# A change to a kernel

A Trainium2 kernel in raw Bass. Each change is traced through the code before it is run; then its result is given, and at the end why.

## The inputs

From the reference program:

~~~python
kernel_name = 'mk_gnn_resnorm_d2_gnn_r8_31c97c'
~~~

The reference program's inputs, by name, type and shape:

~~~text
x: float32 [12500, 64]
src: int32 [400000]
dst: int32 [400000]
edge_attr_64: float32 [400000, 64]
L0_gnn_u: float32 [16, 64]
L0_gnn_W1: float32 [128, 64]
L0_gnn_b1: float32 [64]
L0_gnn_g1: float32 [64]
L0_gnn_be1: float32 [64]
L0_gnn_W2: float32 [128, 64]
L0_gnn_b2: float32 [64]
L0_gnn_g2: float32 [64]
L0_gnn_be2: float32 [64]
L1_gnn_W: float32 [64, 64]
L1_gnn_b: float32 [64]
L1_gnn_eps: float32 []
~~~

## The kernel

This version passes the check below. Parts that the changes do not touch are left out, as marked.

~~~python
import concourse.bass as bass
from concourse import mybir
from contextlib import ExitStack
class Chain:
    def __init__(self, engine, sem, base=0):
        self.engine, self.sem, self.base, self.n = engine, sem, base, 0
    def link(self, instruction):
        self.n += 1
        instruction.then_inc(self.sem, 1)
        self.engine.wait_ge(self.sem, self.base + self.n)
def reuse(engine, sem, n):
    if not (isinstance(n, int) and n == 0):
        engine.wait_ge(sem, n)
def loop_halves(engine, first, end, turn):
    rounds = (end - first) // 2
    with engine.Fori(0, rounds) as k:
        for u in (0, 1):
            turn(k * 2 + (first + u), (first + u) % 2, k + (first + u) // 2)
    for i in range(first + 2 * rounds, end):
        turn(i, i % 2, i // 2)
def gnn_kernel(nc, x, src, dst, edge, W1, b1, g1, be1, W2, b2, g2, be2, W3, b3, eps1, out):
# ... lines 22 to 26 left out
    AX = mybir.AxisListType.X
    ds = bass.ds
    P = 128
    NODES, D = x.shape
    EDGES = edge.shape[0]
    EPS = 1e-5
    TG = 5
    EG = TG * P
    S = 5
    G = EDGES // EG
    SB = G // S
    WIN = 48
    NW = -(-NODES // WIN)
    HC = TG * D
    NP = 125
# ... lines 42 to 44 left out
    PT = S * CT
    PIECES = NT // PT
    CHUNKS = NT // CT
    TABLE_POOL = 3 * NODES // 4
    assert EDGES == G * EG and G == SB * S and SB <= P and NODES == NP * NT and NT == PIECES * PT
    edge_v = edge.rearrange("(g p j) c -> g p j c", p=P, j=TG)
    src_v = src.rearrange("(sb n) -> sb n", sb=SB)
    dst_v = dst.rearrange("(sb n) -> sb n", sb=SB)
    first_v = dst.rearrange("(o g n) -> o g n", o=1, n=EG)[:, :, 0]
    x_v = x.rearrange("(p t) c -> p t c", p=NP)
    out_v = out.rearrange("(p t) c -> p (t c)", p=NP)
    h_dram = nc.dram_tensor("h_scratch", (G, P, HC), fp32, kind="Internal").ap()
    x1_dram = nc.dram_tensor("x1_scratch", (NODES, D), fp32, kind="Internal").ap()
    counts_dram = nc.dram_tensor("counts_scratch", (NODES,), fp32, kind="Internal").ap()
    shares_dram = nc.dram_tensor("shares_scratch", (NODES,), fp32, kind="Internal").ap()
    x1_v = x1_dram.rearrange("(p t) c -> p (t c)", p=NP)
    def col(v):
        return v.rearrange("(a b) -> a b", b=1)
    ctx = ExitStack()
    with ctx:
        def sb(where, name, shape, dt=fp32):
            return where.enter_context(nc.sbuf_tensor(name, shape, dt))
        in_use = []
        def sem(name):
            in_use.append(nc.alloc_semaphore(name))
            return in_use[-1]
        def sems(name):
            return [sem(f"{name}{s}") for s in range(S)]
        def clear_semaphores():
            nc.clear_and_free_semaphores(list(in_use))
            nc.all_engine_barrier()
            in_use.clear()
        steps = ctx.enter_context(nc.semaphore("steps"))
# ... lines 78 to 84 stand in the diff
        src_idx = sb(ctx, "src_idx", [P, (SB + 1) * S * TG], int32)
        rel5 = sb(ctx, "rel5", [P, G, TG])
        base_all = sb(ctx, "base_all", [P, G])
        base_row = sb(ctx, "base_row", [1, SB, 8], int32)
        idx_ring = sb(ctx, "idx_ring", [P, S, TG], int32)
        ident = sb(ctx, "ident", [P, P])
        halves = sb(ctx, "halves", [P, P])
        window = sb(ctx, "window", [P, WIN])
        flag = sb(ctx, "flag", [1, 1], int32)
        W1_sb = sb(ctx, "W1_sb", [2 * D, D])
        W2_sb = sb(ctx, "W2_sb", [2 * D, D])
        W3T = sb(ctx, "W3T", [2 * D, D])
        b1c = sb(ctx, "b1c", [P, 1])
        g1c = sb(ctx, "g1c", [P, 1])
        be1c = sb(ctx, "be1c", [P, 1])
        b2c = sb(ctx, "b2c", [D, 1])
        g2c = sb(ctx, "g2c", [D, 1])
        be2c = sb(ctx, "be2c", [D, 1])
        b3c = sb(ctx, "b3c", [D, 1])
        eps_c = sb(ctx, "eps_c", [P, 1])
        scale1 = sb(ctx, "scale1", [P, D])
        shift1 = sb(ctx, "shift1", [P, D])
        b1_row = sb(ctx, "b1_row", [P, D])
        scale2 = sb(ctx, "scale2", [D, 1])
        shift2 = sb(ctx, "shift2", [D, 1])
        epsP = sb(ctx, "epsP", [P, 1])
        PS = ctx.enter_context(nc.psum_tensor("PS", [P, 8, 512], fp32))
        def banks(first, n, parts, cols):
            return PS[0:parts, first:first + n, :].rearrange("p b c -> p (b c)")[:, 0:cols]
        x3 = x_nodes[:, :].rearrange("p (t c) -> p t c", c=D)
        table_t = table[:, 0:NODES].rearrange("f (p t) -> f t p", t=NT)
        idx_flat = idx_ring[:, :, :].rearrange("p s j -> p (s j)")
        window_regs = [nc.vector.alloc_register(f"window_reg{s}") for s in range(S)]
        def load_windows(dve, i):
            dve.load(window_regs, base_row[0:1, ds(i, 1), 0:S].rearrange("o a q -> o (a q)"))
        def windows_of_turn(dve):
            return [dve.snap(reg, min_val=0, max_val=NODES - 1) for reg in window_regs]
        def index_tiles(rows):
            return rows[:, :].bitcast(fp32).rearrange("sb (q p j) -> sb q j p", q=S, j=TG)
        def turn_indices(pe, n, q, tiles, put):
            for j in range(TG):
                to = banks(2 * (n % 2), 2, P, TG * P)[:, j * P:j * P + SB]
                last = nc.tensor.transpose(to, tiles[:, q, j, :], ident[0:SB, 0:SB])
            last.then_inc(put, 1)
        def take_indices(n, q, to):
            put = banks(2 * (n % 2), 2, P, TG * P).rearrange("p (j c) -> p j c", j=TG)
            return nc.vector.tensor_copy(to.rearrange("p (sb q j) -> p q j sb", q=S, j=TG)[:, q, :, :],
                                         put[:, :, 0:SB])
# ... lines 133 to 137 left out
        with ExitStack() as here:
            dst_rows = sb(here, "dst_rows", [SB, S * EG], int32)
            base_in = sb(here, "base_in", [1, G], int32)
            base_f = sb(here, "base_f", [1, G])
# ... lines 142 to 144 left out
            with ExitStack() as prep:
                src_rows = sb(prep, "src_rows", [SB, S * EG], int32)
                iota_i = sb(prep, "iota_i", [P, WIN], int32)
# ... lines 148 to 155 left out
                with nc.Block() as block:
# ... lines 157 to 173 left out
                    def _(pool):
# ... lines 175 to 186 left out
                        nc.gpsimd.tensor_copy(window[:, :], iota_i[:, :]).then_inc(s_const, 1)
# ... lines 188 to 197 left out
                    def _(dve):
# ... lines 199 to 204 left out
                        for q in range(S):
                            dve.wait_ge(pieces_put, q + 1)
                            take_indices(q, q, src_idx[:, 0:G * TG]).then_inc(pieces_taken, 1)
# ... lines 208 to 226 left out
            hot = sb(here, "hot_a", [P, S, TG, WIN], bf16)
# ... lines 228 to 237 left out
            hot_ready = sems("a_hot_ready")
            count_added = sem("count_added")
            e_loaded = sems("e_loaded")
            gathered = gathered_x
            rows_done = sems("rows_done")
# ... lines 243 to 245 left out
            h_ready = sems("h_ready")
            h_stored = sems("h_stored")
# ... lines 248 to 250 left out
            idx_ready = sems("idx_ready")
# ... lines 252 to 258 left out
            with nc.Block() as block:
                @block.sync
                def _(sp):
                    def turn(i):
                        for s in range(S):
                            reuse(sp, rows_done[s], i)
                            sp.dma_start(Z[:, s, :, D:2 * D], edge_v[i * S + s]).then_inc(e_loaded[s], 16)
# ... lines 266 to 270 left out
                def _(pool):
                    def turn(i):
                        for s in range(S):
                            reuse(pool, idx_ready[s], i)
                            reuse(pool, rows_done[s], i)
                            carry_wait(pool)
                            for j in range(TG):
                                nc.gpsimd.indirect_dma_start(
                                    out=Z[:, s, j, 0:D], out_offset=None, in_=x,
                                    in_offset=bass.IndirectOffsetOnAxis(ap=idx_ring[:, s, j:j + 1], axis=0)
                                ).then_inc(gathered[s], 16)
# ... lines 282 to 285 left out
                def _(pe):
# ... lines 287 to 292 left out
                    for c in range(0, G, 512):
                        n = min(512, G - c)
                        last = nc.tensor.matmul(PS[:, 4 + c // 512, 0:n], ones_row[:, :],
                                                base_f[0:1, c:c + n], start=True, stop=True)
                    last.then_inc(base_put, 1)
# ... lines 298 to 304 left out
                    def turn(i):
                        for s in range(S):
# ... lines 307 to 309 left out
                            pe.wait_ge(e_loaded[s], i * 16 + 16)
                            pe.wait_ge(gathered[s], i * (16 * TG) + 16 * TG)
                            for j in range(TG):
                                last = nc.tensor.transpose(banks(rows_at, 2, P, EG)[:, j * P:(j + 1) * P],
                                                           Z[:, s, j, :], ident[:, :])
                            last.then_inc(rows_done[s], 1)
# ... lines 316 to 318 left out
                            for half in (0, 1):
# ... lines 320 to 322 left out
                                last = nc.tensor.matmul(h[lo:lo + D, 2 * P:HC], W1_sb[:, :],
                                                        ZT[:, 4 * P + lo:4 * P + lo + D], start=True, stop=True)
                            pe.wait_ge(hot_ready[s], i + 1)
                            for j in range(TG):
                                last = nc.tensor.matmul(PS[0:D, 4 + s % 2, HC:HC + WIN], ones_bf[:, :], hot[:, s, j, :],
                                                        start=(j == 0), stop=(j == TG - 1))
                            last.then_inc(ht_put, 1)
# ... lines 330 to 335 left out
                            for j in range(TG):
                                for lo in (0, D):
                                    last = nc.tensor.matmul(PS[lo:lo + D, 6 + s % 2, j * D:(j + 1) * D],
                                                            ZT[:, j * P + lo:j * P + lo + D], W1_sb[:, :],
                                                            start=True, stop=True)
                            last.then_inc(h_put, 1)
# ... lines 342 to 344 left out
                    pe.wait_ge(count_added, G)
# ... lines 346 to 355 left out
                def _(act):
# ... lines 357 to 360 left out
                    def turn(i):
                        for s in range(S):
                            act.wait_ge(rows_done[s], i + 1)
                            reuse(act, h_put, i * S + s)
                            act.activation(ZT[:, :], banks(2 * (s % 2), 2, P, EG), ACT.Copy).then_inc(zt_taken, 1)
                            if s > 0:
                                store(i, s - 1)
                            elif not isinstance(i, int):
                                store(i - 1, S - 1)
# ... lines 370 to 375 left out
                    for s in range(S):
                        act.wait_ge(h_stored[s], 16 * SB)
                @block.vector
                def _(dve):
# ... lines 380 to 387 left out
                    for q in range(S):
                        dve.wait_ge(dst_put, q + 1)
                        take_indices(q, q, rel5[:, :, :].rearrange("p g j -> p (g j)")).then_inc(dst_taken, 1)
# ... lines 391 to 401 left out
                    nc.vector.tensor_tensor(bad[:, :], most[:, :], least[:, :], ALU.add).then_inc(bad_ready, 1)
                    for c in (0, D):
                        last = nc.vector.tensor_tensor(halves[:, c:c + D], ident[:, 0:D], ident[:, D:P], ALU.add)
# ... lines 405 to 412 left out
                    def turn(i):
                        load_windows(dve, i)
                        firsts = windows_of_turn(dve)
                        for s in range(S):
                            g = i * S + s
                            nc.vector.tensor_tensor(
                                hot[:, s, :, :], window[:, :].unsqueeze(1).to_broadcast([P, TG, WIN]),
                                rel5[:, ds(g, 1), :].rearrange("p a t -> p (a t)").unsqueeze(2)
                                .to_broadcast([P, TG, WIN]), ALU.is_equal).then_inc(hot_ready[s], 1)
                            dve.wait_ge(ht_put, g + 1)
                            nc.vector.bn_stats(stats[:, ds(i * (6 * S) + 6 * s, 6)],
                                               PS[:, 4 + s % 2, 0:HC]).then_inc(stats_done, 1)
# ... lines 425 to 454 left out
                    for n, one in enumerate((scale_col, shift_col)):
                        last = nc.vector.tensor_scalar(spread[:, n, :], ident[0:D, 0:D], one[0:D, :], None, ALU.mult)
# ... lines 457 to 461 left out
        def pass_b(here):
            h_turns = sb(here, "h_turns", [P, 2, S, HC])
            normed = sb(here, "normed", [P, 2, S * TG, D])
            hot = sb(here, "hot", [P, 2, S * TG, WIN])
            msg = sb(here, "msg", [P, S, TG, D])
# ... lines 467 to 470 left out
            hot_ready = sem("hot_ready")
            shifted = sem("shifted")
            msg_ready = sem("msg_ready")
            summed = sem("summed")
            added = sem("added")
# ... lines 476 to 479 left out
            with nc.Block() as block:
                @block.sync
                def _(sp):
                    def turn(i, half, n):
                        if not isinstance(i, int) or i >= 2:
                            sp.wait_ge(scaled, (i - 1) * len(SCALE_STEPS))
                        sp.dma_start(h_turns[:, half, :, :], h_dram[ds(i * S, S)].rearrange("g p c -> p g c")
                                     ).then_inc(h_loaded[half], 16)
# ... lines 488 to 492 left out
                    def turn(i, half, n):
                        for s in range(S):
                            pool.wait_ge(scaled, count_of(i, s, SCALE_STEPS))
                            rows = normed[:, half, tiles_of(s), :]
                            nc.gpsimd.tensor_tensor(rows, rows, shift1[:, :].unsqueeze(1).to_broadcast([P, TG, D]),
                                                    ALU.add).then_inc(shifted, 1)
# ... lines 499 to 502 left out
                    def turn(i, half, n):
                        for s in range(S):
                            act.wait_ge(shifted, i * S + s + 1)
                            if not isinstance(i, int) or i >= 1:
                                act.wait_ge(summed, i * S + (s + 1 - S))
                            act.activation(msg[:, s, :, :], normed[:, half, tiles_of(s), :], ACT.Silu
                                           ).then_inc(msg_ready, 1)
# ... lines 510 to 512 left out
                def _(pe):
                    def turn(i, half, n):
                        for s in range(S):
                            pe.wait_ge(hot_ready, count_of(i, s, HOT_STEPS))
                            pe.wait_ge(msg_ready, i * S + s + 1)
                            if not isinstance(i, int) or i >= 1:
                                pe.wait_ge(added, i * S + (s + 2 - S))
                            for j in range(TG):
                                last = nc.tensor.matmul(PS[D:P, s, 0:WIN], msg[:, s, j, :], hot[:, half, s * TG + j, :],
                                                        start=(j == 0), stop=(j == TG - 1))
                            last.then_inc(summed, 1)
# ... lines 524 to 526 left out
                def _(dve):
                    def one_hot(i, half, a, b):
                        nc.vector.tensor_tensor(
                            hot[:, half, a * TG:b * TG, :],
                            window[:, :].unsqueeze(1).to_broadcast([P, (b - a) * TG, WIN]),
                            rel5[:, ds(i * S + a, b - a), :].rearrange("p g t -> p (g t)").unsqueeze(2)
                            .to_broadcast([P, (b - a) * TG, WIN]), ALU.is_equal).then_inc(hot_ready, 1)
# ... lines 534 to 538 left out
                    def add(i, s, first):
                        dve.wait_ge(summed, i * S + s + 1)
                        dve.wait_ge(added, i * S + s + 1)
                        nc.vector.tensor_tensor(table[D:P, ds(first, WIN)], table[D:P, ds(first, WIN)],
                                                PS[D:P, s, 0:WIN], ALU.add).then_inc(added, 1)
                    def turn(i, half, n):
                        firsts = windows_of_turn(dve)
                        dve.wait_ge(h_loaded[half], n * 16 + 16)
                        for s, (a, b) in enumerate(SCALE_STEPS):
                            add(i - 1, s, firsts[s])
                            scale(half, a, b)
                        for s, (a, b) in enumerate(HOT_STEPS, len(SCALE_STEPS)):
                            if s == S - 1:
                                load_windows(dve, i)
                            add(i - 1, s, firsts[s])
                            one_hot(i, half, a, b)
# ... lines 555 to 574 left out
        with ExitStack() as here:
            h_slot = sb(here, "h_slot", [P, TG, D])
            msg = sb(here, "msg_g", [P, TG, 2 * D])
            hot = sb(here, "hot_g", [P, TG, WIN])
# ... lines 579 to 581 left out
            msg_ready = sem("gb_msg_ready")
            hot_ready = sem("gb_hot_ready")
            summed = sem("gb_summed")
            added = sem("gb_added")
# ... lines 586 to 588 left out
            with nc.Block() as block:
                @block.sync
                def _(sp):
                    with sp.If(sp.value_load(flag[0:1, 0:1], min_val=0, max_val=1) > 0):
                        with sp.Fori(0, G) as g:
                            sp.wait_ge(msg_ready, g + 1)
                            sp.dma_start(h_slot[:, :, :].rearrange("p t c -> p (t c)"), h_dram[g]).then_inc(h_in, 16)
                @block.scalar
                def _(act):
                    with act.If(act.value_load(flag[0:1, 0:1], min_val=0, max_val=1) > 0):
                        act.sem_inc(msg_ready, 1)
                        with act.Fori(0, G) as g:
                            act.wait_ge(normed, g + 1)
                            act.wait_ge(added, g * NW + 1)
                            act.activation(msg[:, :, D:2 * D], h_slot[:, :, :], ACT.Silu).then_inc(msg_ready, 1)
                @block.tensor
                def _(pe):
                    with pe.If(pe.value_load(flag[0:1, 0:1], min_val=0, max_val=1) > 0):
                        pe.wait_ge(ones_set, 1)
                        pe.sem_inc(summed, 1)
                        with pe.Fori(0, G) as g:
                            pe.wait_ge(msg_ready, g + 2)
                            carry_wait(pe)
                            with pe.Fori(0, NW) as w:
                                pe.wait_ge(hot_ready, g * NW + w + 1)
                                pe.wait_ge(added, g * NW + w + 1)
                                for j in range(TG):
                                    last = nc.tensor.matmul(PS[:, 1, 0:WIN], msg[:, j, :], hot[:, j, :],
                                                            start=(j == 0), stop=(j == TG - 1))
                                last.then_inc(summed, 1)
                @block.vector
                def _(dve):
                    with dve.If(dve.value_load(flag[0:1, 0:1], min_val=0, max_val=1) > 0):
                        nc.vector.memset(msg[:, :, 0:D], 1.0).then_inc(ones_set, 1)
                        dve.sem_inc(added, 1)
                        dve.sem_inc(moved_on, 1)
                        with dve.Fori(0, G) as g:
# ... lines 626 to 630 left out
                            nc.vector.tensor_tensor(
                                h_slot[:, :, :], h_slot[:, :, :],
                                shift1[:, :].unsqueeze(1).to_broadcast([P, TG, D]), ALU.add).then_inc(normed, 1)
# ... lines 634 to 637 left out
                            with dve.Fori(0, NW) as w:
                                dve.wait_ge(summed, g * NW + w + 1)
                                dve.wait_ge(moved_on, g * NW + w + 1)
                                nc.vector.tensor_tensor(
                                    hot[:, :, :], window[:, :].unsqueeze(1).to_broadcast([P, TG, WIN]),
                                    cur[:, 0, :].unsqueeze(2).to_broadcast([P, TG, WIN]),
                                    ALU.is_equal).then_inc(hot_ready, 1)
                                dve.wait_ge(hot_ready, g * NW + w + 1)
                                nc.vector.tensor_scalar(cur[:, 0, :], cur[:, 0, :], -float(WIN), None,
                                                        ALU.add).then_inc(moved_on, 1)
                                dve.wait_ge(summed, g * NW + w + 2)
                                dve.wait_ge(added, g * NW + w + 1)
                                nc.vector.tensor_tensor(table[:, ds(w * WIN, WIN)], table[:, ds(w * WIN, WIN)],
                                                        PS[:, 1, 0:WIN], ALU.add).then_inc(added, 1)
# ... lines 652 to 655 left out
        def norm_vector(dve, turned, sm, square, mean, var):
            def moment(i):
                dve.wait_ge(sm["squared"], i + 1)
                carry_wait(dve)
                nc.vector.reduce_sum(var[:, ds(i * PT, PT)], square[:, :, :], AX).then_inc(sm["var_ready"], 1)
            def turn(i):
# ... lines 662 to 664 left out
                nc.vector.tensor_tensor(z, z, banks(0, 3, NP, PT * D).rearrange("p (t c) -> p t c", c=D),
                                        ALU.add).then_inc(sm["z_ready"], 1)
# ... lines 667 to 681 left out
        def norm_act(act, sm, square, var, activations):
            def squares(i):
# ... lines 684 to 686 left out
                act.activation(square[:, :, :], x3[:, ds(i * PT, PT), :], ACT.Square).then_inc(sm["squared"], 1)
# ... lines 688 to 697 left out
        def norm_turn_back(pe, i, s, sm, act_ring, act_ready, act_turned):
# ... lines 699 to 702 left out
            for t in range(CT):
                n = s * CT + t
                last = nc.tensor.transpose(banks(0, 3, NP, PT * D)[:, n * D:(n + 1) * D],
                                           act_ring[:, s, t * NP:(t + 1) * NP], ident[0:D, 0:D])
            last.then_inc(act_turned[s], 1)
        clear_semaphores()
        with ExitStack() as here:
# ... lines 710 to 722 left out
            x_loaded = sems("x_loaded")
            x_turned = sems("x_turned")
# ... lines 725 to 732 left out
            xT_ready = sems("xT_ready")
# ... lines 734 to 740 left out
            act_ready = sems("act_ready")
            act_turned = sems("act_turned")
            norm_n = norm_sems("norm_n")
            x1_ready = sems("x1_ready")
            x1_stored = [sems("x1_stored_a"), sems("x1_stored_b")]
            x1_turned = sems("x1_turned")
            x1T_ready = sems("x1T_ready")
# ... lines 748 to 754 left out
            with nc.Block() as block:
                @block.sync
                def _(sp):
                    def turn(i):
                        for s in range(S):
                            reuse(sp, x_turned[s], i)
                            sp.dma_start(x_ring[:, s, :, :], x_v[:, ds((i * S + s) * CT, CT), :]
                                         ).then_inc(x_loaded[s], 16)
# ... lines 763 to 765 left out
                    def turn(i, half, n):
                        for s in range(S):
                            sp.wait_ge(x1_ready[s], i + 1)
                            sp.dma_start(x1_v[:, ds((i * S + s) * (CT * D), CT * D)],
                                         x1_tiles(half, s, 0, CT).rearrange("p t c -> p (t c)")
                                         ).then_inc(x1_stored[half][s], 16)
# ... lines 772 to 777 left out
                def _(pool):
                    pool.dma_start(counts_dram.rearrange("(o n) -> o n", o=1), table[0:1, 0:NODES]).then_inc(counts_out, 16)
# ... lines 780 to 794 left out
                def _(pe):
                    def turn(i):
                        for s in range(S):
                            pe.wait_ge(x_loaded[s], i * 16 + 16)
                            reuse(pe, xT_ready[s], i * 2)
                            carry_wait(pe)
                            for u in range(2):
                                last = nc.tensor.transpose(PS[:, s, u * NP:(u + 1) * NP],
                                                           x_ring[:, s, 2 * u:2 * u + 2, :].rearrange("p t c -> p (t c)"),
                                                           ident[0:NP, 0:NP])
                            last.then_inc(x_turned[s], 1)
# ... lines 806 to 812 left out
                    def turn(i):
                        for s in range(S):
                            if not isinstance(i, int):
                                pe.wait_ge(h2_ready, (i - 1) * S + s + 1)
                            nc.tensor.matmul(PS[0:D, s, 0:CN].rearrange("f (t p) -> f t p", t=CT),
                                             W2_sb[:, :], table_t[:, ds((i * S + s) * CT, CT), :],
                                             start=True, stop=True).then_inc(h2_put, 1)
# ... lines 820 to 823 left out
                    def turn(i):
                        for s in range(S):
                            norm_turn_back(pe, i, s, norm_n, act_ring, act_ready, act_turned)
# ... lines 827 to 830 left out
                    def turn(i, half, n):
                        for s in range(S):
                            pe.wait_ge(x1_ready[s], i + 1)
                            reuse(pe, x1T_ready[s], i * 2)
                            carry_wait(pe)
                            for u in range(2):
                                last = nc.tensor.transpose(PS[:, s, u * NP:(u + 1) * NP],
                                                           x1_tiles(half, s, 2 * u, 2 * u + 2)
                                                           .rearrange("p t c -> p (t c)"), ident[0:NP, 0:NP])
                            last.then_inc(x1_turned[s], 1)
# ... lines 841 to 843 left out
                def _(act):
                    act.wait_ge(counts_out, 16)
                    def turn(i):
                        for s in range(S):
                            act.wait_ge(x_turned[s], i + 1)
                            carry_wait(act)
                            for odd in range(2):
                                act.activation(x_rows(i, s, odd), x_put(s, odd), ACT.Copy).then_inc(xT_ready[s], 1)
# ... lines 852 to 854 left out
                    def turn(i):
                        for s in range(S):
                            act.wait_ge(h2_put, i * S + s + 1)
                            carry_wait(act)
                            act.activation(table_t[0:D, ds((i * S + s) * CT, CT), :],
                                           PS[0:D, s, 0:CN].rearrange("f (t p) -> f t p", t=CT),
                                           ACT.Identity, bias=b2c[:, :]).then_inc(h2_ready, 1)
                    turn(0)
                    with act.Fori(1, PIECES) as i:
# ... lines 864 to 867 left out
                    def silu(i):
                        for s in range(S):
                            reuse(act, act_turned[s], i)
                            carry_wait(act)
                            act.activation(act_ring[:, s, :].rearrange("f (t p) -> f t p", t=CT),
                                           table_t[0:D, ds((i * S + s) * CT, CT), :], ACT.Silu,
                                           bias=shift2[:, :], scale=scale2[:, :]).then_inc(act_ready[s], 1)
                    norm_act(act, norm_n, square, var_z, silu)
                    def turn(i):
                        for s in range(S):
                            act.wait_ge(x1_turned[s], i + 1)
                            carry_wait(act)
                            for odd in range(1 if s in ODD_BY_DVE else 2):
                                act.activation(x_rows(i, s, odd), x_put(s, odd), ACT.Identity,
                                               scale=eps1c[odd * D:(odd + 1) * D, :]).then_inc(x1T_ready[s], 1)
                    turn(0)
                    with act.Fori(1, PIECES) as i:
                        turn(i)
                @block.vector
                def _(dve):
                    chain = Chain(dve, count_chain)
                    nc.vector.tensor_scalar(eps1c[:, :], eps_c[:, :], 1.0, None, ALU.add)
# ... lines 890 to 892 left out
                    for n in range(3):
                        sums = table[D:P, n * QUARTER:(n + 1) * QUARTER]
                        dve.wait_ge(shares_in[n], 16)
                        nc.vector.tensor_tensor(sums, sums, shares[D:P, n, :], ALU.mult).then_inc(means_done, 1)
                    def turn(i):
                        for s in range(S):
                            k = i * S + s
                            dve.wait_ge(h2_ready, k + 1)
                            nc.vector.bn_stats(stats[:, ds(k * 6, 6)], table_t[0:D, ds(k * CT, CT), :]
                                               ).then_inc(h2_stats, 1)
                    turn(0)
                    with dve.Fori(1, PIECES) as i:
                        turn(i)
                    dve.wait_ge(h2_stats, CHUNKS)
                    nc.vector.bn_aggr(moments[:, :], stats[:, :]).then_inc(var2_in, 1)
                    dve.wait_ge(root2, 1)
                    chain = Chain(dve, n_chain)
                    chain.link(nc.vector.reciprocal(root[:, :], root[:, :]))
                    chain.link(nc.vector.tensor_tensor(scale2[:, :], root[:, :], g2c[:, :], ALU.mult))
                    chain.link(nc.vector.tensor_tensor(root[:, :], moments[:, 0:1], scale2[:, :], ALU.mult))
                    nc.vector.tensor_tensor(shift2[:, :], be2c[:, :], root[:, :], ALU.subtract).then_inc(bn2_ready, 1)
                    norm_vector(dve, act_turned, norm_n, square, mean_z, var_z)
                    def turn(i, half, n):
                        for s in range(S):
                            tiles = ds((i * S + s) * CT, CT)
                            if not isinstance(i, int) or i >= 2:
                                dve.wait_ge(x1_turned[s], i - 1)
                                dve.wait_ge(x1_stored[half][s], n * 16)
                            nc.vector.tensor_tensor(x1_tiles(half, s, 0, CT), x3[:, tiles, :],
                                                    var_z[:, tiles].unsqueeze(2).to_broadcast([NP, CT, D]),
                                                    ALU.mult).then_inc(x1_ready[s], 1)
                            if s - 2 in ODD_BY_DVE:
                                dve.wait_ge(x1_turned[s - 2], i + 1)
                                nc.vector.tensor_scalar(x_rows(i, s - 2, 1), x_put(s - 2, 1), eps1c[D:P, :], None,
                                                        ALU.mult).then_inc(x1T_ready[s - 2], 1)
                    turn(0, 0, 0)
                    turn(1, 1, 0)
# ... lines 930 to 1028 stand in the diff
            msg = sb(here, "msg_h", [P, TG, D])
            hot = sb(here, "hot_h", [P, TG, WIN])
            cur = sb(here, "cur_h", [P, 2, TG])
            e_in = sem("gc_e_in")
            idx_in = sem("gc_idx_in")
            rows_in = gathered_general
            sum_in = sem("gc_sum_in")
            msg_ready = sem("gc_msg_ready")
            hot_ready = sem("gc_hot_ready")
            summed = sem("gc_summed")
            added = sem("gc_added")
            moved_on = sem("gc_moved_on")
            gc_chain = sem("gc_chain")
            with nc.Block() as block:
                @block.sync
                def _(sp):
                    with sp.If(sp.value_load(flag[0:1, 0:1], min_val=0, max_val=1) > 0):
                        with sp.Fori(0, G) as g:
                            sp.wait_ge(msg_ready, g + 1)
                            sp.dma_start(E[:, :, :], edge_v[g]).then_inc(e_in, 16)
                @block.gpsimd
                def _(pool):
                    with pool.If(pool.value_load(flag[0:1, 0:1], min_val=0, max_val=1) > 0):
                        with pool.Fori(0, G) as g:
                            pool.wait_ge(idx_in, g + 1)
                            carry_wait(pool)
                            for j in range(TG):
                                nc.gpsimd.indirect_dma_start(
                                    out=X[:, j, :], out_offset=None, in_=x1_dram,
                                    in_offset=bass.IndirectOffsetOnAxis(ap=idx_ring[:, 0, j:j + 1], axis=0)
                                ).then_inc(rows_in, 16)
                @block.scalar
                def _(act):
                    with act.If(act.value_load(flag[0:1, 0:1], min_val=0, max_val=1) > 0):
                        act.sem_inc(msg_ready, 1)
                        with act.Fori(0, G) as g:
                            act.wait_ge(sum_in, g + 1)
                            act.wait_ge(added, g * NW + 1)
                            act.activation(msg[:, :, :], E[:, :, :], ACT.Relu).then_inc(msg_ready, 1)
                @block.tensor
                def _(pe):
                    with pe.If(pe.value_load(flag[0:1, 0:1], min_val=0, max_val=1) > 0):
                        pe.sem_inc(summed, 1)
                        with pe.Fori(0, G) as g:
                            pe.wait_ge(msg_ready, g + 2)
                            carry_wait(pe)
                            with pe.Fori(0, NW) as w:
                                pe.wait_ge(hot_ready, g * NW + w + 1)
                                pe.wait_ge(added, g * NW + w + 1)
                                for j in range(TG):
                                    last = nc.tensor.matmul(PS[D:P, 1, 0:WIN], msg[:, j, :], hot[:, j, :],
                                                            start=(j == 0), stop=(j == TG - 1))
                                last.then_inc(summed, 1)
                @block.vector
                def _(dve):
                    with dve.If(dve.value_load(flag[0:1, 0:1], min_val=0, max_val=1) > 0):
                        dve.sem_inc(added, 1)
                        dve.sem_inc(moved_on, 1)
                        with dve.Fori(0, G) as g:
                            nc.vector.tensor_copy(idx_ring[:, 0, :], src_idx[:, ds(g * TG, TG)]).then_inc(idx_in, 1)
                            dve.wait_ge(e_in, g * 16 + 16)
                            dve.wait_ge(rows_in, g * (16 * TG) + 16 * TG)
                            nc.vector.tensor_tensor(E[:, :, :], X[:, :, :], E[:, :, :], ALU.add).then_inc(sum_in, 1)
                            chain = Chain(dve, gc_chain, g * 6)
                            dve.wait_ge(moved_on, g * NW + 1)
                            outside(dve, chain, cur, rel5[:, ds(g, 1), :].rearrange("p a t -> p (a t)"),
                                    base_all[:, ds(g, 1)], P)
                            carry_wait(dve)
                            with dve.Fori(0, NW) as w:
                                dve.wait_ge(summed, g * NW + w + 1)
                                dve.wait_ge(moved_on, g * NW + w + 1)
                                nc.vector.tensor_tensor(
                                    hot[:, :, :], window[:, :].unsqueeze(1).to_broadcast([P, TG, WIN]),
                                    cur[:, 0, :].unsqueeze(2).to_broadcast([P, TG, WIN]),
                                    ALU.is_equal).then_inc(hot_ready, 1)
                                dve.wait_ge(hot_ready, g * NW + w + 1)
                                nc.vector.tensor_scalar(cur[:, 0, :], cur[:, 0, :], -float(WIN), None,
                                                        ALU.add).then_inc(moved_on, 1)
                                dve.wait_ge(summed, g * NW + w + 2)
                                dve.wait_ge(added, g * NW + w + 1)
                                nc.vector.tensor_tensor(table[D:P, ds(w * WIN, WIN)], table[D:P, ds(w * WIN, WIN)],
                                                        PS[D:P, 1, 0:WIN], ALU.add).then_inc(added, 1)
        clear_semaphores()
        with ExitStack() as here:
# ... lines 1113 to 1116 left out
            lin_put = sems("lin_put")
            act_ready = sems("o_act_ready")
            act_turned = sems("o_act_turned")
# ... lines 1120 to 1122 left out
            with nc.Block() as block:
                @block.sync
                def _(sp):
                    def turn(i):
                        sp.wait_ge(y_ready, i + 1)
                        sp.dma_start(out_v[:, ds(i * (PT * D), PT * D)],
                                     x_nodes[:, ds(i * (PT * D), PT * D)]).then_inc(y_stored, 16)
# ... lines 1130 to 1165 left out
                    def turn(i):
                        y = x3[:, ds(i * PT, PT), :]
                        nc.vector.tensor_tensor(y, y, var_z[:, ds(i * PT, PT)].unsqueeze(2).to_broadcast(wide_z),
                                                ALU.mult).then_inc(y_ready, 1)
# ... lines 1170 to 1191 left out
~~~

## The check

Each version is built for the chip and then run in the instruction-level simulator with its race detector on. The run must end, and the outputs must be finite and agree with the reference within bounds. A version can fail by a data race, a semaphore race, a deadlock, NaN or inf, wrong values, a read of memory that it has not written, or a refusal by the build. The simulator fills memory that was never written with NaN and refuses most reads of bytes that still belong to an earlier tile.

## Change 1, to the kernel above

~~~diff
--- before.py
+++ after.py
@@ -78,7 +78,7 @@
         def carry_wait(engine):
             engine.sem_inc(steps, 1)
         gathered_x = [ctx.enter_context(nc.semaphore(f"gathered_x{s}")) for s in range(S)]
-        gathered_x1 = [ctx.enter_context(nc.semaphore(f"gathered_x1{s}")) for s in range(S)]
+        gathered_x1 = [ctx.enter_context(nc.semaphore(f"gathered_x1{s}")) for s in range(2 * S)]
         gathered_general = ctx.enter_context(nc.semaphore("gathered_general"))
         table = sb(ctx, "table", [P, NODES + WIN])
         x_nodes = sb(ctx, "x_nodes", [NP, NT * D])
@@ -930,99 +930,113 @@
                     loop_halves(dve, 2, PIECES, turn)
         clear_semaphores()
         with ExitStack() as here:
-            E = sb(here, "E", [P, S, TG, D])
-            X = sb(here, "X", [P, S, TG, D])
-            msg = sb(here, "msg_c", [P, S, TG, D])
-            hot = sb(here, "hot_c", [P, S, TG, WIN])
-            e_loaded = sems("c_e_loaded")
+            RING = 2 * S
+            E = sb(here, "E", [P, RING, TG, D])
+            X = sb(here, "X", [P, RING, TG, D])
+            msg = sb(here, "msg_c", [P, RING, TG, D])
+            hot = sb(here, "hot_c", [P, RING, TG, WIN])
+            e_loaded = [sem(f"c_e_loaded{r}") for r in range(RING)]
             gathered = gathered_x1
-            sum_ready = sems("sum_ready")
-            idx_ready = sems("c_idx_ready")
-            hot_ready = sems("c_hot_ready")
-            msg_ready = sems("c_msg_ready")
-            summed = sems("c_summed")
+            sum_ready = sem("sum_ready")
+            hot_ready = sem("c_hot_ready")
+            msg_ready = sem("c_msg_ready")
+            summed = sem("c_summed")
             added = sem("c_added")
-            idx_first = sem("idx_first")
             x1_kept = sem("x1_kept")
+            def later(i):
+                return not isinstance(i, int) or i >= 2
             with nc.Block() as block:
                 @block.sync
                 def _(sp):
-                    def turn(i):
-                        for s in range(S):
-                            reuse(sp, msg_ready[s], i)
-                            sp.dma_start(E[:, s, :, :], edge_v[i * S + s]).then_inc(e_loaded[s], 16)
-                    turn(0)
+                    def turn(i, half, n):
+                        for s in range(S):
+                            r = half * S + s
+                            if later(i):
+                                sp.wait_ge(msg_ready, i * S + (s + 1 - RING))
+                            sp.dma_start(E[:, r, :, :], edge_v[i * S + s]).then_inc(e_loaded[r], 16)
+                    turn(0, 0, 0)
+                    turn(1, 1, 0)
                     sp.dma_start(x_nodes[:, :], x1_v).then_inc(x1_kept, 16)
-                    with sp.Fori(1, SB) as i:
-                        turn(i)
+                    loop_halves(sp, 2, SB, turn)
                     sp.wait_ge(x1_kept, 16)
                 @block.gpsimd
                 def _(pool):
-                    pool.wait_ge(idx_first, 1)
-                    def turn(i):
-                        for s in range(S):
-                            reuse(pool, idx_ready[s], i)
-                            reuse(pool, sum_ready[s], i)
+                    for g in range(G):
+                        r = g % RING
+                        if g >= RING:
+                            pool.wait_ge(sum_ready, g + 1 - RING)
                             carry_wait(pool)
-                            for j in range(TG):
-                                nc.gpsimd.indirect_dma_start(
-                                    out=X[:, s, j, :], out_offset=None, in_=x1_dram,
-                                    in_offset=bass.IndirectOffsetOnAxis(ap=idx_ring[:, s, j:j + 1], axis=0)
-                                ).then_inc(gathered[s], 16)
-                    turn(0)
-                    with pool.Fori(1, SB) as i:
-                        turn(i)
+                        for j in range(TG):
+                            n = g * TG + j
+                            nc.gpsimd.indirect_dma_start(
+                                out=X[:, r, j, :], out_offset=None, in_=x1_dram,
+                                in_offset=bass.IndirectOffsetOnAxis(ap=src_idx[:, n:n + 1], axis=0)
+                            ).then_inc(gathered[r], 16)
                 @block.scalar
                 def _(act):
-                    def turn(i):
-                        for s in range(S):
-                            act.wait_ge(sum_ready[s], i + 1)
-                            reuse(act, summed[s], i)
-                            act.activation(msg[:, s, :, :], E[:, s, :, :], ACT.Relu).then_inc(msg_ready[s], 1)
-                    turn(0)
-                    with act.Fori(1, SB) as i:
-                        turn(i)
+                    def turn(i, half, n):
+                        for s in range(S):
+                            r = half * S + s
+                            act.wait_ge(sum_ready, i * S + s + 1)
+                            if later(i):
+                                act.wait_ge(summed, i * S + (s + 1 - RING))
+                            act.activation(msg[:, r, :, :], E[:, r, :, :], ACT.Relu).then_inc(msg_ready, 1)
+                    turn(0, 0, 0)
+                    turn(1, 1, 0)
+                    loop_halves(act, 2, SB, turn)
                 @block.tensor
                 def _(pe):
-                    def turn(i):
-                        for s in range(S):
-                            pe.wait_ge(msg_ready[s], i + 1)
-                            pe.wait_ge(hot_ready[s], i + 1)
-                            reuse(pe, added, i * S + max(s - 1, 0))
+                    def turn(i, half, n):
+                        for s in range(S):
+                            r = half * S + s
+                            pe.wait_ge(hot_ready, i * S + s + 1)
+                            pe.wait_ge(msg_ready, i * S + s + 1)
+                            if not isinstance(i, int) or i >= 1:
+                                pe.wait_ge(added, i * S + (s + 1 - S))
                             for j in range(TG):
-                                last = nc.tensor.matmul(PS[D:P, s % 2, 0:WIN], msg[:, s, j, :], hot[:, s, j, :],
+                                last = nc.tensor.matmul(PS[D:P, s, 0:WIN], msg[:, r, j, :], hot[:, r, j, :],
                                                         start=(j == 0), stop=(j == TG - 1))
-                            last.then_inc(summed[s], 1)
-                    turn(0)
-                    with pe.Fori(1, SB) as i:
-                        turn(i)
+                            last.then_inc(summed, 1)
+                    turn(0, 0, 0)
+                    turn(1, 1, 0)
+                    loop_halves(pe, 2, SB, turn)
                 @block.vector
                 def _(dve):
-                    nc.vector.tensor_copy(idx_flat, src_idx[:, 0:S * TG]).then_inc(idx_first, 1)
-                    def turn(i):
-                        load_windows(dve, i)
+                    def one_hot(i, half, s):
+                        if later(i):
+                            dve.wait_ge(summed, i * S + (s + 1 - RING))
+                        nc.vector.tensor_tensor(
+                            hot[:, half * S + s, :, :], window[:, :].unsqueeze(1).to_broadcast([P, TG, WIN]),
+                            rel5[:, ds(i * S + s, 1), :].rearrange("p a t -> p (a t)").unsqueeze(2)
+                            .to_broadcast([P, TG, WIN]), ALU.is_equal).then_inc(hot_ready, 1)
+                    def edge_sum(half, s, n):
+                        r = half * S + s
+                        dve.wait_ge(e_loaded[r], n * 16 + 16)
+                        dve.wait_ge(gathered[r], n * (16 * TG) + 16 * TG)
+                        nc.vector.tensor_tensor(E[:, r, :, :], X[:, r, :, :], E[:, r, :, :],
+                                                ALU.add).then_inc(sum_ready, 1)
+                    def add(i, s, first):
+                        dve.wait_ge(summed, i * S + s + 1)
+                        if not isinstance(i, int) or i * S + s > 0:
+                            dve.wait_ge(added, i * S + s)
+                        nc.vector.tensor_tensor(table[D:P, ds(first, WIN)], table[D:P, ds(first, WIN)],
+                                                PS[D:P, s, 0:WIN], ALU.add).then_inc(added, 1)
+                    def turn(i, half, n):
                         firsts = windows_of_turn(dve)
                         for s in range(S):
-                            g = i * S + s
-                            reuse(dve, summed[s], i)
-                            nc.vector.tensor_tensor(
-                                hot[:, s, :, :], window[:, :].unsqueeze(1).to_broadcast([P, TG, WIN]),
-                                rel5[:, ds(g, 1), :].rearrange("p a t -> p (a t)").unsqueeze(2)
-                                .to_broadcast([P, TG, WIN]), ALU.is_equal).then_inc(hot_ready[s], 1)
-                            dve.wait_ge(e_loaded[s], i * 16 + 16)
-                            dve.wait_ge(gathered[s], i * (16 * TG) + 16 * TG)
-                            nc.vector.tensor_tensor(E[:, s, :, :], X[:, s, :, :], E[:, s, :, :],
-                                                    ALU.add).then_inc(sum_ready[s], 1)
-                            nc.vector.tensor_copy(idx_ring[:, s, :],
-                                                  src_idx[:, ds(i * (S * TG) + (S + s) * TG, TG)]
-                                                  ).then_inc(idx_ready[s], 1)
-                            dve.wait_ge(summed[s], i + 1)
-                            reuse(dve, added, g)
-                            nc.vector.tensor_tensor(table[D:P, ds(firsts[s], WIN)], table[D:P, ds(firsts[s], WIN)],
-                                                    PS[D:P, s % 2, 0:WIN], ALU.add).then_inc(added, 1)
-                    turn(0)
-                    with dve.Fori(1, SB) as i:
-                        turn(i)
+                            if s == S - 1:
+                                load_windows(dve, i)
+                            one_hot(i, half, s)
+                            edge_sum(half, s, n)
+                            add(i - 1, s, firsts[s])
+                    load_windows(dve, 0)
+                    for s in range(S):
+                        one_hot(0, 0, s)
+                        edge_sum(0, s, 0)
+                    turn(1, 1, 0)
+                    loop_halves(dve, 2, SB, turn)
+                    for s, first in enumerate(windows_of_turn(dve)):
+                        add(SB - 1, s, first)
         with ExitStack() as here:
             E = sb(here, "E_g", [P, TG, D])
             X = sb(here, "X_g", [P, TG, D])
~~~

### Trace

1. Hunks in order.
- Hunk 1: `gathered_x1` grows from S = 5 to 2·S = 10 semaphores, held in `ctx`.
- Hunk 2, buffers: `E`, `X`, `msg`, `hot` get RING = 10 slots. `e_loaded` has one semaphore per slot. `sum_ready`, `hot_ready`, `msg_ready`, `summed` become single counters. `idx_ready` and `idx_first` go.
- SP, ACT, PE: turns run through `loop_halves`, slot `r = half * S + s`. PE writes bank `s` (0 to 4) instead of `s % 2`.
- Pool: fully unrolled over g, offsets read straight from `src_idx`.
- - DVE: `add` lags one turn, the `idx_ring` copies go, and `load_windows` moves from the top of the turn to `s == S - 1`.

2. Slot arithmetic. `loop_halves(.., 2, SB, ..)` calls `turn(2k+2+u, u, k+1)`, so half = i % 2 and n = i // 2. The tail uses the same values. With g = 5i + s, r = 5·(i % 2) + s = g % 10, which is the pool's `r = g % RING`. Example: i = 3, s = 2 gives g = 17 and r = 7 on both sides. The use number of slot r is g // 10 = n. So `e_loaded[r] >= n*16+16` and `gathered[r] >= n*80+80` are the full counts for that use.

3. Space. Per partition `E`, `X`, `msg` each take 10·TG·D·4 bytes. With P = 2·D (from `PS[D:P]` and `W1_sb` [2D, D]), D = 64: 10·5·64·4 = 12,800 each. `hot` takes 10·5·48·4 = 9,600. The total is 48,000, up from 24,000. For comparison, `pass_b` allocates `h_turns` 12,800, `normed` 12,800, `hot` 9,600 and `msg` 6,400, so 41,600 on top of the same `ctx` tensors, plus whatever its hidden lines add. The new block is 6,400 above that printed part. The total against the limit is not formed here. Semaphores: 10 + 5 here plus 5 more in `ctx`, against 33 before in this block.

4. `E` reuse. Can SP overwrite slot r while group g−10 still uses it? The wait is `msg_ready >= i*S + s + 1 - RING` = g − 9. For g = 10 this is 1: the Relu of group 0, the last reader of `E[:, 0]`, has completed. That Relu itself waited for `sum_ready >= 1`, so the DVE write of the slot is covered as well. `msg_ready` is raised only by ACT, whose queue is strict FIFO, one increment per group. The same chain keeps two DMAs off one `e_loaded[r]`: load g is issued only after `edge_sum` of g−10 passed its wait on that semaphore.

5. `X` reuse. `pool.wait_ge(sum_ready, g + 1 - RING)`: at g = 10 the value is 1, the `edge_sum` that read `X[:, 0]`. That instruction came after the wait `gathered[0] >= 80`, so the next five increments cannot fill the earlier wait. The DVE waits only for the total of all five gathers, never for an intermediate value. Groups 0 to 9 go into fresh slots with no wait.

6. The new offset operand `src_idx[:, n:n+1]`, n = 5g + j. Who writes it? `take_indices(q, q, src_idx[:, 0:G * TG])` in the first block, laid out `(sb q j)`, so column (5·sb + q)·5 + j = 5g + j. The largest n is G·TG − 1, inside the written range. The old copy for turn i+1, slot s read column 25i + (5+s)·5 = 5·(5(i+1)+s), the same column. It is an int32 SBUF tensor of shape [P, 1] at a static offset, the form the operand had as `idx_ring[:, s, j:j+1]`. Several `clear_semaphores()` calls with `all_engine_barrier()` lie between the writer and this read, and the block does not write it. `x1_dram` is written in the previous block; its final waits on `x1_stored` are in left-out lines, and SP's unchanged `x_nodes` load reads it right after the barrier too. Dropping `idx_first` removes only a wait on the `idx_ring` copy.

7. `msg` and `hot` reuse. ACT waits `summed >= g − 9` before rewriting `msg[:, r]`; `one_hot` waits for the same value before rewriting `hot[:, r]`. `summed` sits on the last of the five matmuls. The Trainium skill, "PSUM — Partial Sum Buffer", states that matmuls start and complete in program order, so all five reads of group g−10 are done. PE reads after `hot_ready >= g+1` and `msg_ready >= g+1`, each raised once per group in g order.

8. PSUM banks. Group g writes bank s. The previous user is g−5, read by `add`, whose increment brings `added` to g − 4. PE waits `added >= i*S + s + 1 - S` = g − 4: for i = 1, s = 0 this is 1; for i = 1, s = 4 it is 5. That is exact, since `added` starts at 0 here. `add` waits `summed >= g+1` before reading. Each group has `start=(j == 0)` and its own bank, so only one accumulation group is open per bank.

9. `table` chain. `add` for g waits `added >= g`: g = 0 is called as `add(0, 0, ..)` with an int and skips the wait; g = 1 waits for 1. Overlapping windows are therefore ordered read after write. In the loop i − 1 ≥ 1, and the last calls use i = SB − 1.

10. Deadlock? DVE order in turn 1: hot 5, sum 5, add 0, hot 6, and so on. `add` 0 needs PE group 0, which needs hot 0 and Relu 0, both reachable from the prologue. In turn 2, `one_hot` of g = 10 needs `summed >= 1`, long met; `edge_sum` 10 needs SP load 10 (`msg_ready >= 1`) and gather 10 (`sum_ready >= 1`). `add` 5 needs PE group 5, which needs `added >= 1`, given in turn 1. Each of these waits points to an earlier group or to an earlier stage of the same group, and no cycle forms.

11. Window registers. Turn i must add with the windows of turn i−1. The prologue loads row 0; turn 1 snaps them and uses `firsts[s]` for `add(0, s, ..)`. At s = 4, `load_windows(dve, i)` rewrites all five registers before `add(i - 1, 4, firsts[4])`. Does `firsts[4]` then hold the new row's value? That depends on whether `snap` copies the register; the Trainium skill does not say. The printed code gives evidence: `pass_b` has `if s == S - 1: load_windows(dve, i)` directly before `add(i - 1, s, firsts[s])` with `firsts` snapped at the top of the turn, on the same `window_regs`. If `snap` aliased the register, every fifth group there would be added at the window of the group five later, and the aggregated sums would miss the reference. That run matches, so `firsts[4]` keeps the snapped value across a reload. The epilogue snaps after turn SB−1 loaded row SB−1, which is right, and the old loop loaded the same rows.

12. The following general block still uses `idx_ring[:, 0, :]`, which it writes itself before the pool reads it under `idx_in`. All DMAs of the changed block are waited for: `e_loaded` and `gathered` by DVE, `x1_kept` by SP.

13. Weighing. All waits resolve to exact counts, slots agree over the five engines, and no cycle was found. The riskiest new access is the matmul into `PS[D:P, s, 0:WIN]` against the lagging `add`, closed by `pe.wait_ge(added, i * S + (s + 1 - S))`. What stays open is SBUF space, which was not totalled, and builder limits on the unrolled pool stream and snapped registers. The forecast is a pass, with a build refusal as the main alternative.

Verdict before the run: it passes the check (chance of passing: 80 in 100).

### Result

The version passed the check. It also gave the right result on a Trainium2 chip.

## Why change 1 passed

A near version failed with a data race:

~~~text
PsumBankConflict: PSUM bank conflict (core 0): PE WRITE(PS) and the earlier DVE READ(PS) both use PSUM bank 0, partitions 64-95, and nothing orders them: the earlier instruction is DVE instruction #4540 and engine PE is only synchronized with DVE instructions through #4539.
Prior Instruction I-14525 : DVE TensorTensor out=[dt.float32@table_set:R[DVE_tmp_14530][[12548, 64], [1, 48]]] in=[dt.float32@table_set:R[DVE_tmp_14530][[12548, 64], [1, 48]], dt.float32@PS_set+262144:[[4096, 64], [1, 48]]] op=AluOpType.add  update:S[c_added]++1
[cut]
~~~

From that version to this one (the hunks that bear on the fault; 2 others are left out):

~~~diff
--- before.py
+++ after.py
@@ -992,9 +992,8 @@
                             pe.wait_ge(hot_ready, i * S + s + 1)
                             pe.wait_ge(msg_ready, i * S + s + 1)
-                            if later(i):
-                                pe.wait_ge(added, i * S + (s + 1 - RING))
-                            at = half * WIN
+                            if not isinstance(i, int) or i >= 1:
+                                pe.wait_ge(added, i * S + (s + 1 - S))
                             for j in range(TG):
-                                last = nc.tensor.matmul(PS[D:P, s, at:at + WIN], msg[:, r, j, :], hot[:, r, j, :],
+                                last = nc.tensor.matmul(PS[D:P, s, 0:WIN], msg[:, r, j, :], hot[:, r, j, :],
                                                         start=(j == 0), stop=(j == TG - 1))
                             last.then_inc(summed, 1)
@@ -1017,11 +1016,10 @@
                         nc.vector.tensor_tensor(E[:, r, :, :], X[:, r, :, :], E[:, r, :, :],
                                                 ALU.add).then_inc(sum_ready, 1)
-                    def add(i, half, s, first):
-                        at = half * WIN
+                    def add(i, s, first):
                         dve.wait_ge(summed, i * S + s + 1)
                         if not isinstance(i, int) or i * S + s > 0:
                             dve.wait_ge(added, i * S + s)
                         nc.vector.tensor_tensor(table[D:P, ds(first, WIN)], table[D:P, ds(first, WIN)],
-                                                PS[D:P, s, at:at + WIN], ALU.add).then_inc(added, 1)
+                                                PS[D:P, s, 0:WIN], ALU.add).then_inc(added, 1)
                     def turn(i, half, n):
                         firsts = windows_of_turn(dve)
~~~

The tightest place is the PSUM bank that PE fills and the lagging `add` reads. Group g = 5i + s writes bank `s`, so the bank returns after S = 5 groups, while the SBUF slots return after RING = 10.

The near version treated each bank as two slots, `at = half * WIN`, and waited by ring distance: `added >= i * S + (s + 1 - RING)`, only under `later(i)`. Group 5 then wrote columns 48:96 of bank 0 with no wait on `added`, while the `add` of group 0 read columns 0:48 of that bank. Group 10 waited for `added >= 1`, but the bank's last reader, group 5's `add`, brings it to 6. The message names a PE write and an earlier DVE read raising `c_added`, bank 0, partitions 64-95; the pair is likely groups 5 and 0.

The deciding rule is in the Trainium skill, "PSUM — Partial Sum Buffer": two engines in one bank and quadrant collide even at disjoint columns. The message agrees.

This version waits `pe.wait_ge(added, i * S + (s + 1 - S))` from i = 1, that is g − 4, the count reached when the `add` of group g − 5 completes. `dve.wait_ge(summed, i * S + s + 1)` orders the read after the matmuls.

The trace in hindsight. Step 8 decided it: the previous reader of bank `s` is group g − 5, and the wait g − 4 gives 1 at g = 5 and 5 at g = 9. One count in step 3 is false: the new block allocates 10 + 6 semaphores (`e_loaded`, then `sum_ready`, `hot_ready`, `msg_ready`, `summed`, `added` and `x1_kept`), not 10 + 5. This does not affect the result.

Step 3 left the SBUF total open; the build accepted it, along with the unrolled pool stream. Step 6 rested on left-out waits on `x1_stored`. Step 11 inferred from `pass_b` that `firsts[4]` survives `load_windows`; the matching outputs, on the chip too, bear that out.

To carry over. When an SBUF ring is deepened while PSUM keeps fewer banks than slots, count PE's wait on the PSUM reader by the distance at which the bank returns, not by the ring depth. Different columns of one bank in the same quadrant do not make separate slots.
